# A change to a kernel

A Trainium2 kernel in Tile for eight cores. Each change is traced through the code before it is run; then its result is given, and at the end why.

## The inputs

From the reference program:

~~~python
kernel_name = 'mk_metaformer_d1_conv_nchw256_r4_e692e5'
~~~

The reference program's inputs, by name, type and shape, before any split over the cores:

~~~text
x: bfloat16 [16, 64, 32, 32]
L0_conv_w1: bfloat16 [64, 64, 2, 3]
L0_conv_gamma1: bfloat16 [64]
L0_conv_beta1: bfloat16 [64]
L0_conv_mean1: bfloat16 [64]
L0_conv_var1: bfloat16 [64]
L0_conv_w2: bfloat16 [64, 64, 2, 3]
L0_conv_gamma2: bfloat16 [64]
L0_conv_beta2: bfloat16 [64]
L0_conv_mean2: bfloat16 [64]
L0_conv_var2: bfloat16 [64]
L0_ffn_gate_w: bfloat16 [64, 16]
L0_ffn_gate_b: bfloat16 [16]
L0_ffn_w1: bfloat16 [16, 64, 128]
L0_ffn_w2: bfloat16 [16, 64, 128]
L0_ffn_w3: bfloat16 [16, 128, 64]
~~~

## The kernel

This version passes the check below.

~~~python
from concourse import bass, mybir, tile
from concourse.libnrt import PhysicalAddress, physical_to_logical_core_id
from concourse.masks import make_identity
from concourse.replica_groups import get_dma_mask_from_physical
BF = mybir.dt.bfloat16
F32 = mybir.dt.float32
ACT = mybir.ActivationFunctionType
OP = mybir.AluOpType
AX = mybir.AxisListType
NE = 16
NSEL = 4
YS = ()
TAPS = [(i, j) for i in range(2) for j in range(3)]
def input_shard_spec():
    return {"x": (("core_a", "core_b", "hbm"), None, None, None)}
def kernel(tc, ins, outs):
    nc = tc.nc
    out = outs[0][:]
    ins = {k: v[:] for k, v in ins.items()}
    mm = nc.tensor.matmul
    act = nc.scalar.activation
    V, G = nc.vector, nc.gpsimd
    with tc.sbuf_pool(name="const", bufs=1) as cp, \
         tc.sbuf_pool(name="work", bufs=1) as wp, \
         tc.sbuf_pool(name="stream", bufs=3) as sp, \
         tc.tile_pool(name="dram", bufs=1, space=bass.MemoryType.DRAM) as dp, \
         tc.psum_pool(name="psum", bufs=1) as pp, \
         tc.manual_schedule(engines={mybir.EngineType.PE, mybir.EngineType.Activation, mybir.EngineType.DVE}):
        def pair(name):
            return pp.tile([128, 2, 512], F32, name=name, tag="pair", bufs=2)
        def single(name):
            return pp.tile([128, 512], F32, name=name, tag="single", bufs=3)
        def accum(name):
            return pp.tile([128, 512], F32, name=name, tag="acc", bufs=1)
        x_sb = cp.tile([128, 1024], BF, name="x_sb")
        xv = ins["x"].rearrange("b c h w -> (b c) (h w)")
        wr = [cp.tile([64, 64, 6], BF, name=f"wraw{k}") for k in (1, 2)]
        bnv = [cp.tile([4, 64], BF, name=f"bnv{k}") for k in range(2)]
        nc.scalar.preload_act_table_set("natural_log_exp_and_others")
        nc.sync.dma_start(out=x_sb[:, 0:512], in_=xv[:, 0:512])
        nc.sync.dma_start(out=wr[0][:], in_=ins["L0_conv_w1"].rearrange("o i a b -> o i (a b)"))
        nc.sync.dma_start(out=x_sb[:, 512:1024], in_=xv[:, 512:1024])
        nc.sync.dma_start(out=wr[1][:], in_=ins["L0_conv_w2"].rearrange("o i a b -> o i (a b)"))
        ident = cp.tile([128, 128], BF, name="ident")
        with tc.manual_schedule(engines={mybir.EngineType.Pool}):
            make_identity(nc, ident[:])
            for k, nm in enumerate(("var1", "var2", "gamma1", "gamma2")):
                nc.gpsimd.dma_start(out=bnv[0][k:k + 1, :], in_=ins["L0_conv_" + nm].unsqueeze(0))
        for k, nm in enumerate(("beta1", "beta2", "mean1", "mean2")):
            nc.sync.dma_start(out=bnv[1][k:k + 1, :], in_=ins["L0_conv_" + nm].unsqueeze(0))
        gw = cp.tile([128, 2, NE], BF, name="gw")
        G.memset(gw[:], 0.0)
        for b in range(2):
            nc.sync.dma_start(out=gw[64 * b:64 * b + 64, b, :], in_=ins["L0_ffn_gate_w"])
        gbr = cp.tile([2, 8, NE], BF, name="gbr")
        w1 = cp.tile([128, NE, 128], BF, name="w1")
        w2 = cp.tile([128, NE, 128], BF, name="w2")
        w3 = cp.tile([128, NE, 64], BF, name="w3")
        zero = cp.tile([128, 512], BF, name="zero")
        V.memset(zero[:], 0.0)
        def keep_warm(n, cols=256):
            warm = single("warm")
            for _ in range(n):
                mm(warm[:, 0:cols], zero[:, 0:128], zero[:, 0:cols], start=True, stop=True)
        keep_warm(5, 512)
        J = cp.tile([128, 128], BF, name="J")
        V.memset(J[:], 0.0)
        V.memset(J[0:64, 0:64], 1.0 / 64)
        V.memset(J[64:128, 64:128], 1.0 / 64)
        eps6 = cp.tile([128, 1], F32, name="eps6")
        V.memset(eps6[:], 1e-6)
        eps5 = cp.tile([128, 1], F32, name="eps5")
        V.memset(eps5[:], 1e-5)
        Wb = [cp.tile([128, 6, 128], BF, name=f"Wb{k}") for k in range(2)]
        s_pad = cp.tile([128, 33, 34], BF, name="s_pad")
        a_pad = cp.tile([128, 33, 34], BF, name="a_pad")
        V.memset(s_pad[:, 32, :], 0.0)
        V.memset(s_pad[:, 0:32, 0:1], 0.0)
        V.memset(s_pad[:, 0:32, 33:34], 0.0)
        V.memset(Wb[0][0:64, :, 64:128], 0.0)
        V.memset(Wb[0][64:128, :, 0:64], 0.0)
        C = cp.tile([128, 128], BF, name="C")
        V.tensor_sub(C[:], ident[:], J[:])
        V.memset(a_pad[:, 32, :], 0.0)
        V.memset(a_pad[:, 0:32, 0:1], 0.0)
        V.memset(a_pad[:, 0:32, 33:34], 0.0)
        V.memset(Wb[1][0:64, :, 64:128], 0.0)
        V.memset(Wb[1][64:128, :, 0:64], 0.0)
        ones2 = cp.tile([2, 128], BF, name="ones2")
        V.memset(ones2[:], 1.0)
        tie = cp.tile([1, 8, NE], F32, name="tie")
        G.iota(tie[:], pattern=[[0, 8], [1, NE]], base=0, channel_multiplier=0, allow_small_or_imprecise_dtypes=True)
        tieb = cp.tile([1, 8, NE], BF, name="tieb")
        G.tensor_scalar(tieb[:], tie[:], -(2.0 ** -20), None, OP.mult)
        sel = cp.tile([128, NSEL, 4, 2, 64], BF, name="sel")
        for e in range(NSEL):
            G.tensor_copy(sel[:, e], ident[:, 8 * e:8 * e + 8].rearrange("p (b k) -> p k b", b=2)
                          .unsqueeze(3).to_broadcast([128, 4, 2, 64]))
        nc.sync.dma_start(out=gbr[1:2, :, :], in_=tieb[:])
        nc.sync.dma_start(out=gbr[0:1, :, :], in_=ins["L0_ffn_gate_b"].unsqueeze(0).unsqueeze(1).to_broadcast([1, 8, NE]))
        for b in range(2):
            nc.sync.dma_start(out=w1[64 * b:64 * b + 64, :, :], in_=ins["L0_ffn_w1"].rearrange("e d h -> d e h"))
        for b in range(2):
            nc.sync.dma_start(out=w2[64 * b:64 * b + 64, :, :], in_=ins["L0_ffn_w2"].rearrange("e d h -> d e h"))
        nc.sync.dma_start(out=w3[:], in_=ins["L0_ffn_w3"].rearrange("e h o -> h e o"))
        def cs(c):
            return slice(512 * c, 512 * c + 512)
        d = pair("d")
        ws, wt = {}, {}
        def wsign(k):
            ws[k] = wp.tile([64, 6, 64], BF, name=f"ws{k}")
            act(ws[k][:].rearrange("o t i -> o i t"), wr[k][:], ACT.Sign)
        def wtrans(k, rhs):
            wt[k] = single(f"wt{k}")
            for t in range(6):
                for b in range(2):
                    mm(wt[k][64 * b:64 * b + 64, 64 * t:64 * t + 64], ws[k][:, t, :], rhs, start=True, stop=True)
        def wevac(k):
            wv = wt[k][:, 0:384].rearrange("p (t o) -> p t o", o=64)
            V.tensor_copy(Wb[k][0:64, :, 0:64], wv[0:64])
            nc.scalar.copy(Wb[k][64:128, :, 64:128], wv[64:128])
        def centre(c):
            mm(d[:, c, :], C[:], x_sb[:, cs(c)], start=True, stop=True)
        def sgn(c):
            act(s_pad[:, 16 * c:16 * c + 16, 1:33], d[:, c, :].rearrange("p (h w) -> p h w", w=32), ACT.Sign)
        def conv(dst, W, src, r0, r1, taps=range(6), last=True):
            for k in taps:
                i, j = TAPS[k]
                mm(dst, W[:, k, :], src[:, r0 + i:r1 + i, j:j + 32], start=k == 0, stop=last and k == 5)
        def thr(r0, r1, src):
            V.tensor_scalar(a_pad[:, r0:r1, 1:33], src.rearrange("p (h w) -> p h w", w=32),
                            inv[:, 0:1], nb[:, 0:1], OP.mult, OP.is_gt)
        def square(src):
            q = sp.tile([128, 512], BF, name="dq", bufs=4)
            act(q[:], src, ACT.Square)
            return q
        def variance(q):
            v = single("var")
            mm(v[:], J[:], q[:], start=True, stop=True)
            return v
        def rstd(var, eps):
            ln = sp.tile([128, 512], F32, name="ln")
            rs = sp.tile([128, 512], F32, name="rs")
            act(ln[:], var[:], ACT.Ln, bias=eps[:])
            act(rs[:], ln[:], ACT.Exp, scale=-0.5)
            return rs
        y = wp.tile([128, 1024], BF, name="y")
        x1 = wp.tile([128, 1024], BF, name="x1")
        t = wp.tile([128, 1024], BF, name="t")
        wsign(0)
        centre(0)
        keep_warm(4, 128)
        sgn(0)
        wtrans(0, ident[0:64, 0:64])
        centre(1)
        keep_warm(6, 128)
        wevac(0)
        sgn(1)
        bnp = single("bnp")
        for b in range(2):
            mm(bnp[64 * b:64 * b + 64, 0:4], bnv[0][:], ident[0:4, 0:4], start=True, stop=True)
        lnv = wp.tile([128, 2], F32, name="lnv")
        rsv = wp.tile([128, 2], F32, name="rsv")
        act(lnv[:], bnp[:, 0:2], ACT.Ln, bias=eps5[:])
        act(rsv[:], lnv[:], ACT.Exp, scale=-0.5)
        wsign(1)
        inv = wp.tile([128, 2], F32, name="inv")
        nb = wp.tile([128, 2], F32, name="nb")
        dg = wp.tile([64, 64], BF, name="dg")
        b2 = wp.tile([128, 1], F32, name="b2")
        V.tensor_tensor(inv[:], bnp[:, 2:4], rsv[:], OP.mult)
        V.tensor_scalar(dg[:], ident[0:64, 0:64], inv[0:64, 1:2], None, OP.mult)
        q0 = square(d[:, 0, :])
        q1 = square(d[:, 1, :])
        c1 = pair("c1")
        conv(c1[:, 0, :], Wb[0], s_pad, 0, 16)
        bnq = single("bnq")
        for b in range(2):
            mm(bnq[64 * b:64 * b + 64, 0:4], bnv[1][:], ident[0:4, 0:4], start=True, stop=True)
        V.tensor_tensor(nb[:], bnq[:, 2:4], inv[:], OP.mult)
        V.tensor_tensor(nb[:], nb[:], bnq[:, 0:2], OP.subtract)
        V.tensor_scalar(b2[:], nb[:, 1:2], -1.0, None, OP.mult)
        row = bnq[:, 32:64]
        conv(row, Wb[0], s_pad, 16, 17)
        wtrans(1, dg[:])
        v0 = variance(q0)
        thr(0, 16, c1[:, 0, :])
        wevac(1)
        thr(16, 17, row)
        conv(c1[:, 1, :], Wb[0], s_pad, 16, 32)
        rs0 = rstd(v0, eps6)
        v1 = variance(q1)
        thr(17, 32, c1[:, 1, 32:512])
        V.tensor_tensor(y[:, cs(0)], d[:, 0, :], rs0[:], OP.mult)
        rs1 = rstd(v1, eps6)
        V.tensor_tensor(y[:, cs(1)], d[:, 1, :], rs1[:], OP.mult)
        z = [None, None]
        z[0] = single("z0")
        conv(z[0][:], Wb[1], a_pad, 0, 16, last=False)
        mm(z[0][:], ident[:], y[:, cs(0)], start=False, stop=True)
        d2 = pair("d2")
        z[1] = single("z1")
        def relu(c):
            r = sp.tile([128, 512], BF, name="r")
            act(r[:], z[c][:], ACT.Relu, bias=b2[:])
            return r
        def residual(c, r):
            V.tensor_tensor(x1[:, cs(c)], x_sb[:, cs(c)], r[:], OP.add)
        r0 = relu(0)
        conv(z[1][:], Wb[1], a_pad, 16, 32, taps=range(4), last=False)
        residual(0, r0)
        mm(d2[:, 0, :], C[:], x1[:, cs(0)], start=True, stop=True)
        q0 = square(d2[:, 0, :])
        conv(z[1][:], Wb[1], a_pad, 16, 32, taps=range(4, 6), last=False)
        v0 = variance(q0)
        mm(z[1][:], ident[:], y[:, cs(1)], start=False, stop=True)
        rs0 = rstd(v0, eps5)
        V.tensor_tensor(t[:, cs(0)], d2[:, 0, :], rs0[:], OP.mult)
        r1 = relu(1)
        residual(1, r1)
        keep_warm(4, 512)
        GBs = []
        gp = []
        def gate_logits(c):
            p = accum(f"gate{c}")
            lp = p[:, 0:128]
            mm(lp, ones2[:], gbr[:].rearrange("p k e -> p (k e)"), start=True, stop=False)
            for k in range(4):
                mm(lp[:, 32 * k:32 * k + 32], t[:, 512 * c + 128 * k:512 * c + 128 * k + 128],
                   gw[:].rearrange("p b e -> p (b e)"), start=False, stop=k == 3)
            gp.append(p)
            return lp.rearrange("p (q e) -> p q e", e=NE)
        G2 = [{}, {}]
        def gate_top2(c, L):
            sh = [128, 8, NE]
            g = G2[c]
            for nm in ("oh0", "oh1", "L2", "S", "D"):
                g[nm] = wp.tile(sh, F32, name=f"{nm}{c}")
            for nm in ("m1", "m2"):
                g[nm] = wp.tile([128, 8, 1], F32, name=f"{nm}{c}")
            g["dl"] = wp.tile([128, 8], F32, name=f"dl{c}")
            g["th"] = wp.tile([128, 8], F32, name=f"th{c}")
            V.reduce_max(g["m1"][:, :, 0], L, axis=AX.X)
            V.tensor_tensor(g["oh0"][:], L, g["m1"][:].to_broadcast(sh), OP.is_equal)
            V.scalar_tensor_tensor(g["L2"][:], g["oh0"][:], -1e30, L, OP.mult, OP.add)
            V.reduce_max(g["m2"][:, :, 0], g["L2"][:], axis=AX.X)
            V.tensor_tensor(g["dl"][:], g["m1"][:].rearrange("p q o -> p (q o)"),
                            g["m2"][:].rearrange("p q o -> p (q o)"), OP.subtract)
        def gate_act(c):
            g = G2[c]
            if c == 0:
                act(g["th"][:], g["dl"][:], ACT.Exp, scale=-1.0)
            else:
                act(g["th"][:], g["dl"][:], ACT.Tanh, scale=0.5)
        def gate_hot(c):
            g = G2[c]
            V.tensor_tensor(g["oh1"][:], g["L2"][:], g["m2"][:].to_broadcast([128, 8, NE]), OP.is_equal)
            if c == 0:
                g["S"] = g["oh1"]
            else:
                V.tensor_tensor(g["S"][:], g["oh0"][:], g["oh1"][:], OP.add)
            V.tensor_tensor(g["D"][:], g["oh0"][:], g["oh1"][:], OP.subtract)
        def gate_mix(c):
            g = G2[c]
            th = g["th"]
            if c == 0:
                V.tensor_scalar(th[:], th[:], 1.0, None, OP.add)
                V.reciprocal(th[:], th[:])
            Gt = wp.tile([128, NE, 8], BF, name=f"Gt{c}")
            Dv = g["D"][:]
            V.tensor_tensor(Dv, Dv, th[:].unsqueeze(2).to_broadcast([128, 8, NE]), OP.mult)
            V.tensor_tensor(Gt[:].rearrange("p e (b k) -> p k b e", b=2), Dv.rearrange("p (k b) e -> p k b e", b=2),
                            g["S"][:].rearrange("p (k b) e -> p k b e", b=2), OP.add)
            g["Gt"] = Gt
        def gate_out(c):
            g = gp[c][:, 128:256]
            mm(g, G2[c]["Gt"][:].rearrange("p e q -> p (e q)"), ident[:], start=True, stop=True)
            GT = wp.tile([128, 128], BF, name=f"GT{c}")
            nc.scalar.copy(GT[:], g)
            gd = dp.tile([128, 128], BF, name=f"gd{c}")
            nc.sync.dma_start(out=gd[:], in_=GT[:])
            GB = wp.tile([128, NE, 512], BF, name=f"GB{c}")
            gv = gd[:].rearrange("(e b k) f -> b e (k f)", b=2, k=4)
            cuts = (NSEL, 8, 12, 16) if c == 0 else (0, 4, 8, 12, 16)
            for e0, e1 in zip(cuts[:-1], cuts[1:]):
                for b in range(2):
                    nc.sync.dma_start(out=GB[64 * b:64 * b + 64, e0:e1, :],
                                      in_=gv[b, e0:e1, :].unsqueeze(0).to_broadcast([64, e1 - e0, 512]))
            GBs.append(GB)
            return GT
        def gate_sel(e, GT):
            gs = single("gsel")
            for k in range(4):
                mm(gs[:, 128 * k:128 * k + 128], sel[:, e, k].rearrange("p b c -> p (b c)"), GT[:], start=True, stop=True)
            return gs
        Sm, Hm, Te = {}, {}, {}
        accs = {}
        def up1(c, e):
            s = sp.tile([128, 2, 512], BF, name="s", bufs=7)
            ps = [single("h1") for _ in range(2)]
            for b in range(2):
                mm(ps[b][:], w1[64 * b:64 * b + 64, e, :], t[64 * b:64 * b + 64, cs(c)], start=True, stop=True)
            for b in range(2):
                act(s[:, b, :], ps[b][:], ACT.Silu)
            Sm[c, e] = s
        def gated(c, e, eng=G, gate=None):
            te = sp.tile([128, 512], BF, name="te", bufs=8)
            eng.tensor_tensor(te[:], t[:, cs(c)], GBs[c][:, e, :] if gate is None else gate[:], OP.mult)
            Te[c, e] = te
        H2 = {}
        def up2(c, e):
            p = pair("h2")
            te = Te[c, e]
            for b in range(2):
                mm(p[:, b, :], w2[64 * b:64 * b + 64, e, :], te[64 * b:64 * b + 64, :], start=True, stop=True)
            if e in YS:
                yb = sp.tile([128, 2, 512], BF, name="yb", bufs=2)
                nc.scalar.copy(yb[:], p[:])
                p = yb
            H2[c, e] = p
        def prod(c, e):
            h = sp.tile([128, 2, 512], BF, name="h", bufs=7)
            V.tensor_tensor(h[:], H2[c, e][:], Sm[c, e][:], OP.mult)
            Hm[c, e] = h
        def down(c, e):
            if c not in accs:
                accs[c] = accum("acc")
            for b in range(2):
                mm(accs[c][64 * b:64 * b + 64, :], w3[:, e, :], Hm[c, e][:, b, :], start=e == 0, stop=e == NE - 1)
        def down2(c, e):
            down(c, e)
            down(c, e + 1)
        ov = out.rearrange("(r b) c h w -> (b c) r (h w)", b=2)
        def send_to_rank0(c, parts):
            n = 512 // parts
            mine = [wp.tile([128, n], BF, name=f"mine{c}{q}") for q in range(parts)]
            at = [slice(512 * c + n * q, 512 * c + n * q + n) for q in range(parts)]
            for q in range(parts):
                V.scalar_tensor_tensor(mine[q][:], accs[c][:, n * q:n * q + n], 1.0 if c == 0 else 0.5, x1[:, at[q]], OP.mult, OP.add)
            ev = inbox
            with tc.collective(replica_groups=[list(range(8))], shared_outs=[v[:] for v in ev], sems=parts) as cc:
                for arm in tc.SwitchCoreId([mybir.EngineType.Pool]):
                    phys = int(arm) % 128
                    rank = arm.logical % 8
                    chip = {physical_to_logical_core_id(p, arm.node_id_4) % 8: p for p in range(phys - phys % 8, phys - phys % 8 + 8)}
                    if rank == 0:
                        inc = sum(bin(get_dma_mask_from_physical(chip[r], phys)).count("1") for r in range(1, 8))
                        cc.wait_entry_barrier(synchronizes=[v[:] for v in ev])
                        for q in range(parts):
                            cc.wait_inc(cc.sems[q], inc, acquire=[ev[q][:]])
                    else:
                        to = PhysicalAddress.from_phys(chip[0], node_id=arm.node_id_4)
                        for q in range(parts):
                            cc.remote_dma(ev[q][:, rank, :], mine[q][:], remote_sem=cc.sems[q], pid=to.pnc, routing_id=to.rid,
                                          dma_engine_mask=get_dma_mask_from_physical(phys, chip[0]))
            for q in range(parts):
                nc.sync.dma_start(out=ov[:, 0:1, at[q]], in_=mine[q][:].unsqueeze(1))
                nc.sync.dma_start(out=ov[:, 1:8, at[q]], in_=ev[q][:, 1:8, :])
        def finish(c, parts):
            n = 512 // parts
            mine = [wp.tile([128, n], BF, name=f"mine{c}{q}") for q in range(parts)]
            ev = [wp.tile([128, 8, n], BF, name=f"every{c}{q}") for q in range(parts)]
            at = [slice(512 * c + n * q, 512 * c + n * q + n) for q in range(parts)]
            for q in range(parts):
                V.scalar_tensor_tensor(mine[q][:], accs[c][:, n * q:n * q + n], 1.0 if c == 0 else 0.5, x1[:, at[q]], OP.mult, OP.add)
            with tc.collective(replica_groups=[list(range(8))], shared_outs=[v[:] for v in ev], sems=parts) as cc:
                for q in range(parts):
                    cc.remote_dma_broadcast_einops(ev[q][:], mine[q][:], remote_sem=cc.sems[q], repeat="R p f -> S p R f")
                for q in range(parts):
                    cc.wait_inc(cc.sems[q], 16, acquire=[ev[q][:]])
                    nc.sync.dma_start(out=ov[:, :, at[q]], in_=ev[q][:])
        inbox = [wp.tile([128, 8, 256], BF, name=f"inbox{q}") for q in range(2)]
        for v in inbox:
            G.memset(v[:], 0.0)
        L0 = gate_logits(0)
        mm(d2[:, 1, :], C[:], x1[:, cs(1)], start=True, stop=True)
        keep_warm(4, 512)
        q1 = square(d2[:, 1, :])
        v1 = variance(q1)
        keep_warm(6, 512)
        gate_top2(0, L0)
        gate_act(0)
        ln1 = sp.tile([128, 512], F32, name="ln")
        rs1 = sp.tile([128, 512], F32, name="rs")
        act(ln1[:], v1[:], ACT.Ln, bias=eps5[:])
        act(rs1[:], ln1[:], ACT.Exp, scale=-0.5)
        gate_hot(0)
        gate_mix(0)
        GT = gate_out(0)
        nc.scalar.preload_act_table_set("silu_and_others")
        V.tensor_tensor(t[:, cs(1)], d2[:, 1, :], rs1[:], OP.mult)
        gs = [gate_sel(e, GT) for e in range(2)]
        gated(0, 0, V, gs[0])
        gated(0, 1, V, gs[1])
        up1(0, 0)
        L1 = gate_logits(1)
        up2(0, 0)
        for e in range(2, NSEL):
            g = gate_sel(e, GT)
            nc.scalar.copy(GBs[0][:, e, :], g[:])
        gate_top2(1, L1)
        up1(0, 1)
        gate_act(1)
        up1(0, 2)
        for e in range(2, 5):
            gated(0, e)
        seq = [(c, e) for c in range(2) for e in range(NE)]
        N = len(seq)
        for n in range(N):
            if n + 5 < N:
                gated(*seq[n + 5])
            if n + 1 < N:
                up2(*seq[n + 1])
            prod(*seq[n])
            if n == 0:
                gate_hot(1)
                gate_mix(1)
            if n == 1:
                gate_out(1)
            if n >= 2:
                down(*seq[n - 2])
            if n + 3 < N:
                up1(*seq[n + 3])
            if n >= 2 and seq[n - 2] == (0, NE - 1):
                finish(0, 1)
        down2(*seq[N - 2])
        send_to_rank0(1, 2)
~~~

## The check

Each version is built for the chip and then run in the instruction-level simulator with its race detector on. The run must end, and the outputs must be finite and agree with the reference within bounds. A version can fail by a data race, a semaphore race, a deadlock, NaN or inf, wrong values, a read of memory that it has not written, or a refusal by the build. The simulator fills memory that was never written with NaN and refuses most reads of bytes that still belong to an earlier tile. Tile gives a tile its slot at its first write; tiles of one tag take their slots in the order in which the code first writes them, while other ready work may be reordered; a deadlock over slots is found when the kernel is built. The race detector takes semaphore waits and drains, with what follows from them, as order. Queue order serves between TensorE's matmuls and transposes, except in the row-tile case below; on another engine it does not order a compute instruction's write after an earlier compute instruction's read, whatever the distance. It also counts as data races, when nothing orders them, two engines on one PSUM bank and 32-partition quadrant, reads included; two matmuls from different row tiles of one tiling mode into one bank and quadrant; and two Pool instructions in which different Q7 cores both read or both write the same 16 partitions, the cores being counted from each operand's start partition. A wait on an engine's compute instruction covers its earlier compute instructions. Most reads of SBUF or PSUM bytes last written under another tensor's name are refused, padding included.

## Change 1, to the kernel above

~~~diff
--- before.py
+++ after.py
@@ -40,14 +40,14 @@
         nc.sync.dma_start(out=x_sb[:, 0:512], in_=xv[:, 0:512])
         nc.sync.dma_start(out=wr[0][:], in_=ins["L0_conv_w1"].rearrange("o i a b -> o i (a b)"))
         nc.sync.dma_start(out=x_sb[:, 512:1024], in_=xv[:, 512:1024])
+        for k, nm in enumerate(("var1", "var2", "gamma1", "gamma2")):
+            nc.sync.dma_start(out=bnv[0][k:k + 1, :], in_=ins["L0_conv_" + nm].unsqueeze(0))
         nc.sync.dma_start(out=wr[1][:], in_=ins["L0_conv_w2"].rearrange("o i a b -> o i (a b)"))
         ident = cp.tile([128, 128], BF, name="ident")
         with tc.manual_schedule(engines={mybir.EngineType.Pool}):
             make_identity(nc, ident[:])
-            for k, nm in enumerate(("var1", "var2", "gamma1", "gamma2")):
-                nc.gpsimd.dma_start(out=bnv[0][k:k + 1, :], in_=ins["L0_conv_" + nm].unsqueeze(0))
-        for k, nm in enumerate(("beta1", "beta2", "mean1", "mean2")):
-            nc.sync.dma_start(out=bnv[1][k:k + 1, :], in_=ins["L0_conv_" + nm].unsqueeze(0))
+            for k, nm in enumerate(("beta1", "beta2", "mean1", "mean2")):
+                nc.gpsimd.dma_start(out=bnv[1][k:k + 1, :], in_=ins["L0_conv_" + nm].unsqueeze(0))
         gw = cp.tile([128, 2, NE], BF, name="gw")
         G.memset(gw[:], 0.0)
         for b in range(2):
@@ -62,7 +62,8 @@
             warm = single("warm")
             for _ in range(n):
                 mm(warm[:, 0:cols], zero[:, 0:128], zero[:, 0:cols], start=True, stop=True)
-        keep_warm(5, 512)
+        keep_warm(4, 512)
+        keep_warm(1, 128)
         J = cp.tile([128, 128], BF, name="J")
         V.memset(J[:], 0.0)
         V.memset(J[0:64, 0:64], 1.0 / 64)
@@ -71,21 +72,19 @@
         V.memset(eps6[:], 1e-6)
         eps5 = cp.tile([128, 1], F32, name="eps5")
         V.memset(eps5[:], 1e-5)
-        Wb = [cp.tile([128, 6, 128], BF, name=f"Wb{k}") for k in range(2)]
+        Wb = [cp.tile([128, 6, 64], BF, name=f"Wb{k}") for k in range(2)]
         s_pad = cp.tile([128, 33, 34], BF, name="s_pad")
         a_pad = cp.tile([128, 33, 34], BF, name="a_pad")
         V.memset(s_pad[:, 32, :], 0.0)
         V.memset(s_pad[:, 0:32, 0:1], 0.0)
         V.memset(s_pad[:, 0:32, 33:34], 0.0)
-        V.memset(Wb[0][0:64, :, 64:128], 0.0)
-        V.memset(Wb[0][64:128, :, 0:64], 0.0)
         C = cp.tile([128, 128], BF, name="C")
         V.tensor_sub(C[:], ident[:], J[:])
         V.memset(a_pad[:, 32, :], 0.0)
         V.memset(a_pad[:, 0:32, 0:1], 0.0)
         V.memset(a_pad[:, 0:32, 33:34], 0.0)
-        V.memset(Wb[1][0:64, :, 64:128], 0.0)
-        V.memset(Wb[1][64:128, :, 0:64], 0.0)
+        ident2 = cp.tile([128, 128], BF, name="ident2")
+        V.tensor_scalar(ident2[:], ident[:], 2.0, None, OP.mult)
         ones2 = cp.tile([2, 128], BF, name="ones2")
         V.memset(ones2[:], 1.0)
         tie = cp.tile([1, 8, NE], F32, name="tie")
@@ -105,28 +104,34 @@
         nc.sync.dma_start(out=w3[:], in_=ins["L0_ffn_w3"].rearrange("e h o -> h e o"))
         def cs(c):
             return slice(512 * c, 512 * c + 512)
-        d = pair("d")
+        d = [pair(f"d{c}")[:, 0, :] for c in range(2)]
         ws, wt = {}, {}
         def wsign(k):
             ws[k] = wp.tile([64, 6, 64], BF, name=f"ws{k}")
             act(ws[k][:].rearrange("o t i -> o i t"), wr[k][:], ACT.Sign)
         def wtrans(k, rhs):
-            wt[k] = single(f"wt{k}")
+            if k not in wt:
+                wt[k] = single(f"wt{k}")
             for t in range(6):
                 for b in range(2):
                     mm(wt[k][64 * b:64 * b + 64, 64 * t:64 * t + 64], ws[k][:, t, :], rhs, start=True, stop=True)
         def wevac(k):
             wv = wt[k][:, 0:384].rearrange("p (t o) -> p t o", o=64)
-            V.tensor_copy(Wb[k][0:64, :, 0:64], wv[0:64])
-            nc.scalar.copy(Wb[k][64:128, :, 64:128], wv[64:128])
+            nc.scalar.copy(Wb[k][:], wv)
+        def add_y(c):
+            for b in range(2):
+                p = slice(64 * b, 64 * b + 64)
+                mm(z[c][p, :], ident[p, p], y[p, cs(c)], start=False, stop=True)
         def centre(c):
-            mm(d[:, c, :], C[:], x_sb[:, cs(c)], start=True, stop=True)
+            mm(d[c], C[:], x_sb[:, cs(c)], start=True, stop=True)
         def sgn(c):
-            act(s_pad[:, 16 * c:16 * c + 16, 1:33], d[:, c, :].rearrange("p (h w) -> p h w", w=32), ACT.Sign)
+            act(s_pad[:, 16 * c:16 * c + 16, 1:33], d[c].rearrange("p (h w) -> p h w", w=32), ACT.Sign)
         def conv(dst, W, src, r0, r1, taps=range(6), last=True):
             for k in taps:
                 i, j = TAPS[k]
-                mm(dst, W[:, k, :], src[:, r0 + i:r1 + i, j:j + 32], start=k == 0, stop=last and k == 5)
+                for b in range(2):
+                    p = slice(64 * b, 64 * b + 64)
+                    mm(dst[p], W[p, k, :], src[p, r0 + i:r1 + i, j:j + 32], start=k == 0, stop=last and k == 5)
         def thr(r0, r1, src):
             V.tensor_scalar(a_pad[:, r0:r1, 1:33], src.rearrange("p (h w) -> p h w", w=32),
                             inv[:, 0:1], nb[:, 0:1], OP.mult, OP.is_gt)
@@ -153,53 +158,54 @@
         sgn(0)
         wtrans(0, ident[0:64, 0:64])
         centre(1)
-        keep_warm(6, 128)
         wevac(0)
+        keep_warm(4, 128)
         sgn(1)
-        bnp = single("bnp")
-        for b in range(2):
-            mm(bnp[64 * b:64 * b + 64, 0:4], bnv[0][:], ident[0:4, 0:4], start=True, stop=True)
+        q0 = square(d[0])
         lnv = wp.tile([128, 2], F32, name="lnv")
         rsv = wp.tile([128, 2], F32, name="rsv")
-        act(lnv[:], bnp[:, 0:2], ACT.Ln, bias=eps5[:])
-        act(rsv[:], lnv[:], ACT.Exp, scale=-0.5)
-        wsign(1)
         inv = wp.tile([128, 2], F32, name="inv")
         nb = wp.tile([128, 2], F32, name="nb")
         dg = wp.tile([64, 64], BF, name="dg")
         b2 = wp.tile([128, 1], F32, name="b2")
+        bnp = single("bnp")
+        c1 = [accum("c1a"), single("c1b")]
+        def bn_rows(k):
+            for b in range(2):
+                mm(bnp[64 * b:64 * b + 64, 4 * k:4 * k + 4], bnv[k][:], ident[0:4, 0:4], start=True, stop=True)
+        conv(c1[0][:], Wb[0], s_pad, 0, 16, taps=range(2))
+        bn_rows(0)
+        bn_rows(1)
+        act(lnv[:], bnp[:, 0:2], ACT.Ln, bias=eps5[:])
+        act(rsv[:], lnv[:], ACT.Exp, scale=-0.5)
         V.tensor_tensor(inv[:], bnp[:, 2:4], rsv[:], OP.mult)
         V.tensor_scalar(dg[:], ident[0:64, 0:64], inv[0:64, 1:2], None, OP.mult)
-        q0 = square(d[:, 0, :])
-        q1 = square(d[:, 1, :])
-        c1 = pair("c1")
-        conv(c1[:, 0, :], Wb[0], s_pad, 0, 16)
-        bnq = single("bnq")
-        for b in range(2):
-            mm(bnq[64 * b:64 * b + 64, 0:4], bnv[1][:], ident[0:4, 0:4], start=True, stop=True)
-        V.tensor_tensor(nb[:], bnq[:, 2:4], inv[:], OP.mult)
-        V.tensor_tensor(nb[:], nb[:], bnq[:, 0:2], OP.subtract)
+        wsign(1)
+        V.tensor_tensor(nb[:], bnp[:, 6:8], inv[:], OP.mult)
+        V.tensor_tensor(nb[:], nb[:], bnp[:, 4:6], OP.subtract)
         V.tensor_scalar(b2[:], nb[:, 1:2], -1.0, None, OP.mult)
-        row = bnq[:, 32:64]
+        q1 = square(d[1])
+        conv(c1[0][:], Wb[0], s_pad, 0, 16, taps=range(2, 6))
+        wt[1] = single("wt1")
+        row = bnp[:, 32:64]
         conv(row, Wb[0], s_pad, 16, 17)
         wtrans(1, dg[:])
         v0 = variance(q0)
-        thr(0, 16, c1[:, 0, :])
+        thr(0, 16, c1[0][:])
         wevac(1)
         thr(16, 17, row)
-        conv(c1[:, 1, :], Wb[0], s_pad, 16, 32)
+        conv(c1[1][:], Wb[0], s_pad, 16, 32, taps=range(2))
         rs0 = rstd(v0, eps6)
-        v1 = variance(q1)
-        thr(17, 32, c1[:, 1, 32:512])
-        V.tensor_tensor(y[:, cs(0)], d[:, 0, :], rs0[:], OP.mult)
-        rs1 = rstd(v1, eps6)
-        V.tensor_tensor(y[:, cs(1)], d[:, 1, :], rs1[:], OP.mult)
+        V.tensor_tensor(y[:, cs(0)], d[0], rs0[:], OP.mult)
         z = [None, None]
         z[0] = single("z0")
-        conv(z[0][:], Wb[1], a_pad, 0, 16, last=False)
-        mm(z[0][:], ident[:], y[:, cs(0)], start=False, stop=True)
-        d2 = pair("d2")
-        z[1] = single("z1")
+        conv(z[0][:], Wb[1], a_pad, 0, 16, taps=range(3), last=False)
+        v1 = variance(q1)
+        conv(z[0][:], Wb[1], a_pad, 0, 16, taps=range(3, 6), last=False)
+        rs1 = rstd(v1, eps6)
+        add_y(0)
+        conv(c1[1][:], Wb[0], s_pad, 16, 32, taps=range(2, 6))
+        d2 = [pair(f"d2{c}")[:, 0, :] for c in range(2)]
         def relu(c):
             r = sp.tile([128, 512], BF, name="r")
             act(r[:], z[c][:], ACT.Relu, bias=b2[:])
@@ -207,18 +213,20 @@
         def residual(c, r):
             V.tensor_tensor(x1[:, cs(c)], x_sb[:, cs(c)], r[:], OP.add)
         r0 = relu(0)
-        conv(z[1][:], Wb[1], a_pad, 16, 32, taps=range(4), last=False)
         residual(0, r0)
-        mm(d2[:, 0, :], C[:], x1[:, cs(0)], start=True, stop=True)
-        q0 = square(d2[:, 0, :])
-        conv(z[1][:], Wb[1], a_pad, 16, 32, taps=range(4, 6), last=False)
+        thr(17, 32, c1[1][:, 32:512])
+        V.tensor_tensor(y[:, cs(1)], d[1], rs1[:], OP.mult)
+        mm(d2[0], C[:], x1[:, cs(0)], start=True, stop=True)
+        q0 = square(d2[0])
+        z[1] = single("z1")
+        conv(z[1][:], Wb[1], a_pad, 16, 32, taps=range(1), last=False)
         v0 = variance(q0)
-        mm(z[1][:], ident[:], y[:, cs(1)], start=False, stop=True)
+        conv(z[1][:], Wb[1], a_pad, 16, 32, taps=range(1, 6), last=False)
+        add_y(1)
         rs0 = rstd(v0, eps5)
-        V.tensor_tensor(t[:, cs(0)], d2[:, 0, :], rs0[:], OP.mult)
+        V.tensor_tensor(t[:, cs(0)], d2[0], rs0[:], OP.mult)
         r1 = relu(1)
         residual(1, r1)
-        keep_warm(4, 512)
         GBs = []
         gp = []
         def gate_logits(c):
@@ -228,10 +236,14 @@
             for k in range(4):
                 mm(lp[:, 32 * k:32 * k + 32], t[:, 512 * c + 128 * k:512 * c + 128 * k + 128],
                    gw[:].rearrange("p b e -> p (b e)"), start=False, stop=k == 3)
+            if c == 1:
+                Ls = wp.tile([128, 128], F32, name="Ls")
+                nc.scalar.copy(Ls[:], lp)
+                return Ls[:].rearrange("p (q e) -> p q e", e=NE)
             gp.append(p)
             return lp.rearrange("p (q e) -> p q e", e=NE)
         G2 = [{}, {}]
-        def gate_top2(c, L):
+        def gate_steps(c, L):
             sh = [128, 8, NE]
             g = G2[c]
             for nm in ("oh0", "oh1", "L2", "S", "D"):
@@ -239,44 +251,49 @@
             for nm in ("m1", "m2"):
                 g[nm] = wp.tile([128, 8, 1], F32, name=f"{nm}{c}")
             g["dl"] = wp.tile([128, 8], F32, name=f"dl{c}")
-            g["th"] = wp.tile([128, 8], F32, name=f"th{c}")
+            th = wp.tile([128, 8], F32, name=f"th{c}")
             V.reduce_max(g["m1"][:, :, 0], L, axis=AX.X)
+            yield
             V.tensor_tensor(g["oh0"][:], L, g["m1"][:].to_broadcast(sh), OP.is_equal)
+            yield
             V.scalar_tensor_tensor(g["L2"][:], g["oh0"][:], -1e30, L, OP.mult, OP.add)
+            yield
             V.reduce_max(g["m2"][:, :, 0], g["L2"][:], axis=AX.X)
+            yield
             V.tensor_tensor(g["dl"][:], g["m1"][:].rearrange("p q o -> p (q o)"),
                             g["m2"][:].rearrange("p q o -> p (q o)"), OP.subtract)
-        def gate_act(c):
-            g = G2[c]
             if c == 0:
-                act(g["th"][:], g["dl"][:], ACT.Exp, scale=-1.0)
+                act(th[:], g["dl"][:], ACT.Exp, scale=-1.0)
             else:
-                act(g["th"][:], g["dl"][:], ACT.Tanh, scale=0.5)
-        def gate_hot(c):
-            g = G2[c]
-            V.tensor_tensor(g["oh1"][:], g["L2"][:], g["m2"][:].to_broadcast([128, 8, NE]), OP.is_equal)
+                act(th[:], g["dl"][:], ACT.Tanh, scale=0.5)
+            V.tensor_tensor(g["oh1"][:], g["L2"][:], g["m2"][:].to_broadcast(sh), OP.is_equal)
+            yield
             if c == 0:
                 g["S"] = g["oh1"]
             else:
                 V.tensor_tensor(g["S"][:], g["oh0"][:], g["oh1"][:], OP.add)
             V.tensor_tensor(g["D"][:], g["oh0"][:], g["oh1"][:], OP.subtract)
-        def gate_mix(c):
-            g = G2[c]
-            th = g["th"]
+            yield
             if c == 0:
                 V.tensor_scalar(th[:], th[:], 1.0, None, OP.add)
                 V.reciprocal(th[:], th[:])
             Gt = wp.tile([128, NE, 8], BF, name=f"Gt{c}")
             Dv = g["D"][:]
             V.tensor_tensor(Dv, Dv, th[:].unsqueeze(2).to_broadcast([128, 8, NE]), OP.mult)
+            yield
             V.tensor_tensor(Gt[:].rearrange("p e (b k) -> p k b e", b=2), Dv.rearrange("p (k b) e -> p k b e", b=2),
                             g["S"][:].rearrange("p (k b) e -> p k b e", b=2), OP.add)
             g["Gt"] = Gt
+            yield
+            g["GT"] = gate_out(c)
         def gate_out(c):
-            g = gp[c][:, 128:256]
+            g = gp[c][:, 128:256] if c == 0 else single("gt1")[:, 0:128]
             mm(g, G2[c]["Gt"][:].rearrange("p e q -> p (e q)"), ident[:], start=True, stop=True)
             GT = wp.tile([128, 128], BF, name=f"GT{c}")
-            nc.scalar.copy(GT[:], g)
+            if c == 0:
+                V.tensor_copy(GT[:], g)
+            else:
+                nc.scalar.copy(GT[:], g)
             gd = dp.tile([128, 128], BF, name=f"gd{c}")
             nc.sync.dma_start(out=gd[:], in_=GT[:])
             GB = wp.tile([128, NE, 512], BF, name=f"GB{c}")
@@ -288,55 +305,55 @@
                                       in_=gv[b, e0:e1, :].unsqueeze(0).to_broadcast([64, e1 - e0, 512]))
             GBs.append(GB)
             return GT
-        def gate_sel(e, GT):
-            gs = single("gsel")
+        def gate_sel(e, GT, gs):
             for k in range(4):
                 mm(gs[:, 128 * k:128 * k + 128], sel[:, e, k].rearrange("p b c -> p (b c)"), GT[:], start=True, stop=True)
-            return gs
         Sm, Hm, Te = {}, {}, {}
         accs = {}
-        def up1(c, e):
-            s = sp.tile([128, 2, 512], BF, name="s", bufs=7)
+        def up1(c, e, lo=0, hi=512):
+            s = sp.tile([128, 2, 512], BF, name="s", bufs=7)[:, :, 0:hi - lo]
             ps = [single("h1") for _ in range(2)]
             for b in range(2):
-                mm(ps[b][:], w1[64 * b:64 * b + 64, e, :], t[64 * b:64 * b + 64, cs(c)], start=True, stop=True)
-            for b in range(2):
-                act(s[:, b, :], ps[b][:], ACT.Silu)
-            Sm[c, e] = s
+                mm(ps[b][:, 0:hi - lo], w1[64 * b:64 * b + 64, e, :], t[64 * b:64 * b + 64, 512 * c + lo:512 * c + hi], start=True, stop=True)
+            for b in range(2):
+                act(s[:, b, :], ps[b][:, 0:hi - lo], ACT.Silu)
+            Sm[c, e, lo] = s
         def gated(c, e, eng=G, gate=None):
             te = sp.tile([128, 512], BF, name="te", bufs=8)
-            eng.tensor_tensor(te[:], t[:, cs(c)], GBs[c][:, e, :] if gate is None else gate[:], OP.mult)
+            eng.tensor_tensor(te[:], t[:, cs(c)], GBs[c][:, e, :] if gate is None else gate, OP.mult)
             Te[c, e] = te
         H2 = {}
-        def up2(c, e):
-            p = pair("h2")
+        def up2(c, e, lo=0, hi=512):
+            p = pair("h2")[:, :, 0:hi - lo]
             te = Te[c, e]
             for b in range(2):
-                mm(p[:, b, :], w2[64 * b:64 * b + 64, e, :], te[64 * b:64 * b + 64, :], start=True, stop=True)
-            if e in YS:
-                yb = sp.tile([128, 2, 512], BF, name="yb", bufs=2)
-                nc.scalar.copy(yb[:], p[:])
-                p = yb
-            H2[c, e] = p
-        def prod(c, e):
-            h = sp.tile([128, 2, 512], BF, name="h", bufs=7)
-            V.tensor_tensor(h[:], H2[c, e][:], Sm[c, e][:], OP.mult)
-            Hm[c, e] = h
-        def down(c, e):
-            if c not in accs:
-                accs[c] = accum("acc")
-            for b in range(2):
-                mm(accs[c][64 * b:64 * b + 64, :], w3[:, e, :], Hm[c, e][:, b, :], start=e == 0, stop=e == NE - 1)
-        def down2(c, e):
-            down(c, e)
-            down(c, e + 1)
+                mm(p[:, b, :], w2[64 * b:64 * b + 64, e, :], te[64 * b:64 * b + 64, lo:hi], start=True, stop=True)
+            H2[c, e, lo] = p
+        def prod(c, e, lo=0, hi=512):
+            h = sp.tile([128, 2, 512], BF, name="h", bufs=7)[:, :, 0:hi - lo]
+            V.tensor_tensor(h, H2[c, e, lo], Sm[c, e, lo], OP.mult)
+            Hm[c, e, lo] = h
+        SPLIT = 3
+        part = wp.tile([128, 512], F32, name="part")
+        def down(c, e, lo=0, hi=512):
+            half = hi - lo < 512
+            key = (c, half)
+            if key not in accs:
+                accs[key] = accum("acc")
+                if c == 1 and not half:
+                    mm(accs[key][:], ident2[:], x1[:, cs(1)], start=True, stop=False)
+            for b in range(2):
+                mm(accs[key][64 * b:64 * b + 64, lo:hi], w3[:, e, :], Hm[c, e, lo][:, b, :],
+                   start=e == 0 and c == 0 or half and e == NE - SPLIT, stop=e == NE - 1 or c == 1 and e == NE - SPLIT - 1)
+            if c == 1 and e == NE - SPLIT - 1:
+                act(part[:], accs[key][:], ACT.Copy, scale=0.5)
         ov = out.rearrange("(r b) c h w -> (b c) r (h w)", b=2)
-        def send_to_rank0(c, parts):
-            n = 512 // parts
-            mine = [wp.tile([128, n], BF, name=f"mine{c}{q}") for q in range(parts)]
-            at = [slice(512 * c + n * q, 512 * c + n * q + n) for q in range(parts)]
-            for q in range(parts):
-                V.scalar_tensor_tensor(mine[q][:], accs[c][:, n * q:n * q + n], 1.0 if c == 0 else 0.5, x1[:, at[q]], OP.mult, OP.add)
+        at = [slice(512 + 256 * q, 768 + 256 * q) for q in range(2)]
+        mine = [wp.tile([128, 256], BF, name=f"mine1{q}") for q in range(2)]
+        def combine(q):
+            V.scalar_tensor_tensor(mine[q][:], accs[1, True][:, 256 * q:256 * q + 256], 0.5, part[:, 256 * q:256 * q + 256], OP.mult, OP.add)
+        def send_to_rank0():
+            parts = 2
             ev = inbox
             with tc.collective(replica_groups=[list(range(8))], shared_outs=[v[:] for v in ev], sems=parts) as cc:
                 for arm in tc.SwitchCoreId([mybir.EngineType.Pool]):
@@ -362,7 +379,7 @@
             ev = [wp.tile([128, 8, n], BF, name=f"every{c}{q}") for q in range(parts)]
             at = [slice(512 * c + n * q, 512 * c + n * q + n) for q in range(parts)]
             for q in range(parts):
-                V.scalar_tensor_tensor(mine[q][:], accs[c][:, n * q:n * q + n], 1.0 if c == 0 else 0.5, x1[:, at[q]], OP.mult, OP.add)
+                V.scalar_tensor_tensor(mine[q][:], accs[c, False][:, n * q:n * q + n], 1.0 if c == 0 else 0.5, x1[:, at[q]], OP.mult, OP.add)
             with tc.collective(replica_groups=[list(range(8))], shared_outs=[v[:] for v in ev], sems=parts) as cc:
                 for q in range(parts):
                     cc.remote_dma_broadcast_einops(ev[q][:], mine[q][:], remote_sem=cc.sems[q], repeat="R p f -> S p R f")
@@ -373,55 +390,63 @@
         for v in inbox:
             G.memset(v[:], 0.0)
         L0 = gate_logits(0)
-        mm(d2[:, 1, :], C[:], x1[:, cs(1)], start=True, stop=True)
+        mm(d2[1], C[:], x1[:, cs(1)], start=True, stop=True)
         keep_warm(4, 512)
-        q1 = square(d2[:, 1, :])
+        q1 = square(d2[1])
         v1 = variance(q1)
-        keep_warm(6, 512)
-        gate_top2(0, L0)
-        gate_act(0)
+        steps = gate_steps(0, L0)
+        for _ in range(5):
+            next(steps)
         ln1 = sp.tile([128, 512], F32, name="ln")
         rs1 = sp.tile([128, 512], F32, name="rs")
         act(ln1[:], v1[:], ACT.Ln, bias=eps5[:])
         act(rs1[:], ln1[:], ACT.Exp, scale=-0.5)
-        gate_hot(0)
-        gate_mix(0)
-        GT = gate_out(0)
+        keep_warm(4, 512)
         nc.scalar.preload_act_table_set("silu_and_others")
-        V.tensor_tensor(t[:, cs(1)], d2[:, 1, :], rs1[:], OP.mult)
-        gs = [gate_sel(e, GT) for e in range(2)]
-        gated(0, 0, V, gs[0])
-        gated(0, 1, V, gs[1])
+        for _ in steps:
+            pass
+        GT = G2[0]["GT"]
+        V.tensor_tensor(t[:, cs(1)], d2[1], rs1[:], OP.mult)
         up1(0, 0)
+        gs = pair("gsel")
+        for e in range(2):
+            gate_sel(e, GT, gs[:, e, :])
+        for e in range(2):
+            gated(0, e, V, gs[:, e, :])
+        g2 = single("gsel2")
+        gate_sel(2, GT, g2[:])
+        nc.scalar.copy(GBs[0][:, 2, :], g2[:])
+        up2(0, 0)
+        up1(0, 1)
+        g3 = single("gsel3")
+        gate_sel(3, GT, g3[:])
+        nc.scalar.copy(GBs[0][:, 3, :], g3[:])
+        up2(0, 1)
         L1 = gate_logits(1)
-        up2(0, 0)
-        for e in range(2, NSEL):
-            g = gate_sel(e, GT)
-            nc.scalar.copy(GBs[0][:, e, :], g[:])
-        gate_top2(1, L1)
-        up1(0, 1)
-        gate_act(1)
         up1(0, 2)
         for e in range(2, 5):
             gated(0, e)
-        seq = [(c, e) for c in range(2) for e in range(NE)]
+        steps = gate_steps(1, L1)
+        seq = [(c, e, 0, 512) for c in range(2) for e in range(NE)][:2 * NE - SPLIT]
+        seq += [(1, e, lo, lo + 256) for lo in (0, 256) for e in range(NE - SPLIT, NE)]
         N = len(seq)
-        for n in range(N):
-            if n + 5 < N:
-                gated(*seq[n + 5])
-            if n + 1 < N:
+        todo = [(c, e) for c in range(2) for e in range(NE)][5:]
+        for n in range(N + 2):
+            if todo:
+                gated(*todo.pop(0))
+            if 2 <= n + 1 < N:
                 up2(*seq[n + 1])
-            prod(*seq[n])
-            if n == 0:
-                gate_hot(1)
-                gate_mix(1)
-            if n == 1:
-                gate_out(1)
+            if n < N:
+                prod(*seq[n])
+            if n >= 1:
+                next(steps, None)
             if n >= 2:
-                down(*seq[n - 2])
+                c, e, lo, hi = seq[n - 2]
+                down(c, e, lo, hi)
+                if c == 1 and e == NE - 1:
+                    combine(lo // 256)
             if n + 3 < N:
                 up1(*seq[n + 3])
-            if n >= 2 and seq[n - 2] == (0, NE - 1):
+            if n >= 2 and seq[n - 2][:2] == (0, NE - 1):
                 finish(0, 1)
-        down2(*seq[N - 2])
-        send_to_rank0(1, 2)
+        send_to_rank0()
~~~

### Trace

1. Hunks in order:
   - The bnv[0] loads move to the sync queue and the bnv[1] loads to the Pool queue.
   - The first warm-up is split in two.
   - `Wb` shrinks to [128, 6, 64] and its zero fills go. `ident2` (2·identity) is added.
   - `d` and `d2` become two pair tiles each, with bank 0 used.
   - `conv` and `add_y` issue 64-row matmuls per half. `wevac` is one ScalarE copy.
   - bnp and bnq merge. `c1` becomes an acc tile plus a single tile.
   - The stem is reordered: z0, v1, the rest of c1b, then z1.
   - The gate becomes a generator. Gate 1's logits are copied to `Ls`, and its transpose uses a single tile.
   - `up1`, `up2`, `prod` and `down` take column ranges, and the last three experts run as halves. `part` and `combine` are new.
   - The main loop is rewritten with `todo`, N=35 and 37 trips.

2. Are the half-block convolutions right? `wtrans` puts ws[:,t,:].T @ rhs at partitions 64b, columns 64t, so `Wb[k][64b+i, t, o]` holds both copies. `nc.scalar.copy(Wb[k][:], wv)` writes all 128×6×64 elements, so no zero block is needed. `mm(dst[p], W[p, k, :], src[p, ...])` has K=64 and M=64: b=0 uses rows 0-63 and output 0-63, b=1 uses rows 64-127 and output 64-127. One bank receives two row tiles, but in quadrants {0,1} and {2,3}, so they are not a pair in one bank and quadrant. `add_y` uses the same tile positions. By the Trainium skill's PSUM page the start flag clears the bank only in the written quadrants, so b=1's start leaves b=0's bits alone.

3. The merged bnp bank: `bn_rows(0)` writes columns 0:4 and `bn_rows(1)` columns 4:8, both with start. Single matmuls need no bits, and the clear leaves data. The ScalarE Ln reads 0:2. VectorE's `inv` needs rsv, so it follows. `nb` reads 6:8 (means) and 4:6 (betas), which matches the bnv[1] order beta1, beta2, mean1, mean2; in bnq these were 2:4 and 0:2. Row tiles: `bn_rows` has b=1 from rows 0-3 into quadrants 2,3, and `conv(row...)` has b=1 from rows 64-127 into the same quadrants. Can they overlap? K=4 and K=64 give different tile sizes, and the row conv also waits for VectorE's reads of that bank, which waited for `bn_rows`. Two ways closed.

4. Slots of tag single (3), by first write: warm, warm, warm, wt0, warm, bnp, wt1, v0, c1b, z0, v1, z1, v0', warm, v1'.
   - c1b starts with bnp, wt1 and v0 alive. bnp's last reader is `thr(16, 17, row)`, written before and needing only earlier PE work.
   - z0 needs wt1 freed by `wevac(1)`. v1 needs v0 freed by the Ln of `rstd(v0, eps6)`. Both are written earlier.
   - z1 starts with c1b, z0 and v1 alive. `relu(0)`, `thr(17,32)` and `rstd(v1)` all precede it.
   
   Creating `single("c1b")` before wt1 does not matter, since slots follow first writes. No cycle.

5. Tag pair (2): d0, d1, d20, d21, gsel, h2(0,0), h2(0,1), and so on. d20 needs y(0)'s read of d0; d21 needs y(1)'s read. gsel needs the t(0) read, h2(0,0) needs `t[:, cs(1)]`, and h2(0,1) needs the two VectorE `gated` reads of gsel. Each precedes its user in the code. At n=1 `up2(seq[2])` needs prod(0), issued at n=0. Free.

6. Tag acc (1): c1a, gate0, gate1, acc(0), acc(1,False), acc(1,True). gate1 waits for `V.tensor_copy(GT[:], g)`, which precedes it. acc(0) begins at n=2, after the `Ls` copy. `finish(0,1)` runs at n=17 and `down(1,0)` at n=18. acc(1,True) starts at n=31, after `act(part...)` at n=30. That act waits only for PE work up to down(1,12), so PE waiting on it is no cycle.

7. Stem order on the engines. PE's z0 taps need a_pad rows 0-16, from `thr(0,16)` and `thr(16,17)`. VectorE then does y0, residual(0), thr(17,32). residual(0) needs relu(0), which needs add_y(0), which needs y0; all earlier. thr(17,32) needs c1b's taps 2-5, which PE issues after add_y(0). `c1[0]` taps 0-1 read s_pad rows 0-15 only; taps 3-5 read row 16 from sgn(1), issued before. ScalarE's `rstd(v1)` precedes relu(0), and PE gives v1 before the last z0 taps. Consistent orders.

8. The gate generator. Five `next` calls run m1, oh0, L2, m2, then dl with the act and oh1. The rest gives S, D, the mix, Gt, then `gate_out`. For c=0, D·p+oh1 gives p and 1−p; for c=1, S+D·tanh gives twice the gates. In the loop steps begin at n=1, so gate_out(1) lands at n=9. `todo` starts at (0,5), and (1,0) is popped at n=11, after GBs[1] exists. GB0 columns 0 and 1 are never read, because experts 0 and 1 use gsel; 2 and 3 are written by the ScalarE copies. Nothing unwritten is read.

9. Main loop. The pre-loop code gives up1 for 0-2 and up2 for 0-1; the loop gives up2 from index 2 and up1 from index 3. Middle, n=17: down(0,15), finish. Index 28 is (1,12), indices 29-31 are the lo=0 halves, 32-34 the lo=256 halves. The last trip n=36 does down of index 34 and combine(1). te tile k reuses k−8's slot, read at n=k−9, while gated(k) is issued at n=k−5. te 29-31 serve both halves and no later te is written. s and h with 7 slots have prod(n−4) and down(n−5) behind them.

10. Values of the second half. `mm(accs[key][:], ident2[:], x1..., start=True)` covers all quadrants, and every later down in that tile has start False; e=0 with c=1 gives False, as needed. part = 0.5·(2·x1 + Σ over 13 experts). combine adds 0.5·Σ of the last three. Right.

11. Does the lo=256 start at e=13 destroy the lo=0 half? It clears bits, not data, and lo=0 ended at index 31. combine(0) is issued at n=33 and PE writes that bank again at n=34. Tile serializes two engines on one bank of one tensor, so no collision. Half tiles read only written columns: 0:256 of h1, h2, s and h.

12. Operand legality: `combine` has one PSUM tensor input plus F32 SBUF. `act(..., ACT.Copy, scale=0.5)` reads PSUM and writes SBUF; the Trainium skill's ScalarE page gives out = func(scale·in + bias), so scaling in Copy fits. Square and Copy are fillers, and Exp and Ln share a set before the silu preload. PSUM is 4+3+1=8 banks. SBUF grows by about 1.3 KiB net, small.

13. Collective: `mine` is now written by combine before it, and inbox, semaphores and waits are unchanged. finish keeps its own local `mine` and `at`, and reads `accs[c, False]`, which exists. The names hold.

14. Weighing: no step leaves a fault standing. The riskiest new access is the restart of the acc bank at lo=256 beside combine(0)'s read, closed by combine(0) being issued first on the same tile, with same-bank serialization. Next come the 64-row conv tiles, closed by `dst[p]` keeping the quadrants apart. The expectation is that the version passes.

Verdict before the run: it passes the check (chance of passing: 82 in 100).

### Result

The version passed the check.

## Why change 1 passed

A near version deadlocked:

~~~text
concourse.bass_interp.DeadlockException: Deadlock detected!
Tile acc_544 (needed by I-545, InstMatmult from kernel.py::342) is waiting for a slot of tag 'acc' (without tag= or offset=, a tile's tag is its name) of pool 'psum' (bufs=1); all of that tag's slots are held by gate1_482.
Tile te_625 (needed by I-626, InstTensorTensor from kernel.py::319) is waiting for a slot of tag 'te' (without tag= or offset=, a tile's tag is its name) of pool 'stream' (bufs=8); all of that tag's slots are held by te_499, te_501, te_512, te_536, te_554, te_571, te_588, te_607.
If the tiles on a line above must be live at the same time, raise bufs= for their tag or give some of them another tag.
[cut]
~~~

From that version to this one:

~~~diff
--- before.py
+++ after.py
@@ -188,5 +188,5 @@
         conv(c1[0][:], Wb[0], s_pad, 0, 16, taps=range(2, 6))
         wt[1] = single("wt1")
-        row = wt[1][:, 384:416]
+        row = bnp[:, 32:64]
         conv(row, Wb[0], s_pad, 16, 17)
         wtrans(1, dg[:])
@@ -237,4 +237,8 @@
                 mm(lp[:, 32 * k:32 * k + 32], t[:, 512 * c + 128 * k:512 * c + 128 * k + 128],
                    gw[:].rearrange("p b e -> p (b e)"), start=False, stop=k == 3)
+            if c == 1:
+                Ls = wp.tile([128, 128], F32, name="Ls")
+                nc.scalar.copy(Ls[:], lp)
+                return Ls[:].rearrange("p (q e) -> p q e", e=NE)
             gp.append(p)
             return lp.rearrange("p (q e) -> p q e", e=NE)
@@ -284,5 +288,5 @@
             g["GT"] = gate_out(c)
         def gate_out(c):
-            g = gp[c][:, 128:256]
+            g = gp[c][:, 128:256] if c == 0 else single("gt1")[:, 0:128]
             mm(g, G2[c]["Gt"][:].rearrange("p e q -> p (e q)"), ident[:], start=True, stop=True)
             GT = wp.tile([128, 128], BF, name=f"GT{c}")
~~~

The place most likely to break is tag `acc`, which has one slot. Gate 1's logits are written there before the main loop. The changed loop advances the gate only by `next(steps, None)` from n=1, so `gate_out(1)` is reached at n=9, while `down` for (0,0) needs the slot at n=2.

In the near version `g = gp[c][:, 128:256]` put gate 1's transpose in the same tile. That matmul stood on the PE queue behind the first `down`, which waited for the tile to be released. The message names this: `acc_544` waits while `gate1_482` holds the slot. The `te_625` line is likely the consequence: the `up2` matmuls that read `te` stand behind the stuck matmul.

Here `nc.scalar.copy(Ls[:], lp)` is gate tile 1's last use, issued before the loop. The VectorE steps read `Ls`, and `single("gt1")[:, 0:128]` takes the transpose. In the kernel before the change, `gate_out(1)` ran at n=1, ahead of the first `down`, which protected the shared tile.

The rule is in the code (`bufs=1`, manual order on PE) and in the message: a slot is free only after its tile's last access.

On a chip. No chip run of this version is shown, and a pass in the simulator leaves that open.

The trace in hindsight. The forecast was right. Step 6 decided it: `acc(0) begins at n=2, after the Ls copy`; with step 8's `gate_out(1) lands at n=9` it gives both ends of the near deadlock. Recounted, index 0 goes down at n=2 and the ninth `next` falls at n=9. Step 4's list ends at v1' and so leaves out `gt1`. That tile is safe: earlier `h1` tiles are released by Silu calls already issued, and its own reader is the ScalarE copy that follows. The pass settles for the checker the restart of the accumulator bank beside `combine(0)` and the 64-row tiles sharing banks.

To carry over. When a computation is spread over loop trips under a manual schedule, find the last use of each tile in a one-slot PSUM tag and check that it is issued before the first write of the tag's next tile on the same engine.
